# Source of the zero operand in the Vector engine's ReLU-and-sum of the layer products

A Trainium2 kernel in raw Bass, reviewed for correctness before it was run.

## The reference

~~~python
import numpy as np
import jax
import jax.numpy as jnp
def _softmax(x, axis=-1):
    return jax.nn.softmax(x, axis=axis)
def _gelu(x):
    return jax.nn.gelu(x, approximate=True)
def _silu(x):
    return jax.nn.silu(x)
def _sigmoid(x):
    return jax.nn.sigmoid(x)
def _layernorm(x, axis=-1, eps=1e-05):
    m = jnp.mean(x, axis=axis, keepdims=True)
    v = jnp.var(x, axis=axis, keepdims=True)
    return (x - m) / jnp.sqrt(v + eps)
def _scatter_add(tgt, idx, src, axis=0):
    return tgt.at[idx].add(src)
def _segment_sum(src, seg, n):
    return jax.ops.segment_sum(src, seg, n)
kernel_name = 'mk_dlrm_tower_d1_rec_r8_147a77'
def setup_inputs(seed: int=0):
    np.random.seed(seed)
    _w = jnp.asarray
    def _rec_inputs():
        import jax
        import jax.numpy as jnp
        _tk = jax.random.key(seed)
        dense_ctx = jax.random.normal(jax.random.fold_in(_tk, 190), (512, 16), jnp.float32)
        ids = jnp.stack([jax.random.randint(jax.random.fold_in(_tk, 200 + f), (512,), 0, v, jnp.int32) for f, v in enumerate([1250, 1250, 12500, 1000, 12500, 1250, 12500, 1000, 1250, 1250, 1250, 12500, 12500, 1250, 12500, 12500])], axis=1)
        tbl_0 = 0.05 * jax.random.normal(jax.random.fold_in(_tk, 500 + 0), (1250, 256), jnp.float32)
        tbl_1 = 0.05 * jax.random.normal(jax.random.fold_in(_tk, 500 + 1), (1250, 256), jnp.float32)
        tbl_2 = 0.05 * jax.random.normal(jax.random.fold_in(_tk, 500 + 2), (12500, 256), jnp.float32)
        tbl_3 = 0.05 * jax.random.normal(jax.random.fold_in(_tk, 500 + 3), (1000, 256), jnp.float32)
        tbl_4 = 0.05 * jax.random.normal(jax.random.fold_in(_tk, 500 + 4), (12500, 256), jnp.float32)
        tbl_5 = 0.05 * jax.random.normal(jax.random.fold_in(_tk, 500 + 5), (1250, 256), jnp.float32)
        tbl_6 = 0.05 * jax.random.normal(jax.random.fold_in(_tk, 500 + 6), (12500, 256), jnp.float32)
        tbl_7 = 0.05 * jax.random.normal(jax.random.fold_in(_tk, 500 + 7), (1000, 256), jnp.float32)
        tbl_8 = 0.05 * jax.random.normal(jax.random.fold_in(_tk, 500 + 8), (1250, 256), jnp.float32)
        tbl_9 = 0.05 * jax.random.normal(jax.random.fold_in(_tk, 500 + 9), (1250, 256), jnp.float32)
        tbl_10 = 0.05 * jax.random.normal(jax.random.fold_in(_tk, 500 + 10), (1250, 256), jnp.float32)
        tbl_11 = 0.05 * jax.random.normal(jax.random.fold_in(_tk, 500 + 11), (12500, 256), jnp.float32)
        tbl_12 = 0.05 * jax.random.normal(jax.random.fold_in(_tk, 500 + 12), (12500, 256), jnp.float32)
        tbl_13 = 0.05 * jax.random.normal(jax.random.fold_in(_tk, 500 + 13), (1250, 256), jnp.float32)
        tbl_14 = 0.05 * jax.random.normal(jax.random.fold_in(_tk, 500 + 14), (12500, 256), jnp.float32)
        tbl_15 = 0.05 * jax.random.normal(jax.random.fold_in(_tk, 500 + 15), (12500, 256), jnp.float32)
        _rk = jax.random.fold_in(_tk, 7)
        W_top1 = 0.125 * jax.random.normal(jax.random.fold_in(_tk, 801), (64, 512), jnp.float32)
        W_top2 = 0.0441942 * jax.random.normal(jax.random.fold_in(_tk, 802), (512, 256), jnp.float32)
        W_top3 = 0.0625 * jax.random.normal(jax.random.fold_in(_tk, 803), (256, 1), jnp.float32)
        b_top1 = jnp.zeros((512,), jnp.float32)
        b_top2 = jnp.zeros((256,), jnp.float32)
        return (dense_ctx, ids, tbl_0, tbl_1, tbl_2, tbl_3, tbl_4, tbl_5, tbl_6, tbl_7, tbl_8, tbl_9, tbl_10, tbl_11, tbl_12, tbl_13, tbl_14, tbl_15, W_top1, b_top1, W_top2, b_top2, W_top3)
    dense_ctx, ids, tbl_0, tbl_1, tbl_2, tbl_3, tbl_4, tbl_5, tbl_6, tbl_7, tbl_8, tbl_9, tbl_10, tbl_11, tbl_12, tbl_13, tbl_14, tbl_15, W_top1, b_top1, W_top2, b_top2, W_top3 = _rec_inputs()
    def _L0_rec_setup():
        import jax, jax.numpy as jnp
        import numpy as np
        B, F, E = (512, 16, 256)
        N_LAYERS = 3
        key = jax.random.key(seed)
        k1, k2, k3 = jax.random.split(key, 3)
        x = jax.random.normal(k1, (B, F, E), dtype=jnp.float32)
        Ws = jax.random.normal(k2, (N_LAYERS, F, F * F), dtype=jnp.float32) * 0.05
        bs = jax.random.normal(k3, (N_LAYERS, F), dtype=jnp.float32) * 0.05
        return {'x': x, 'Ws': Ws, 'bs': bs}
    _L0_rec_all = _L0_rec_setup()
    _L0_rec_in = {k: v for k, v in _L0_rec_all.items() if k in ('Ws', 'bs')}
    del _L0_rec_all
    return {'dense_ctx': dense_ctx, 'ids': ids, 'tbl_0': tbl_0, 'tbl_1': tbl_1, 'tbl_2': tbl_2, 'tbl_3': tbl_3, 'tbl_4': tbl_4, 'tbl_5': tbl_5, 'tbl_6': tbl_6, 'tbl_7': tbl_7, 'tbl_8': tbl_8, 'tbl_9': tbl_9, 'tbl_10': tbl_10, 'tbl_11': tbl_11, 'tbl_12': tbl_12, 'tbl_13': tbl_13, 'tbl_14': tbl_14, 'tbl_15': tbl_15, 'W_top1': W_top1, 'b_top1': b_top1, 'W_top2': W_top2, 'b_top2': b_top2, 'W_top3': W_top3, 'L0_rec_Ws': _L0_rec_in['Ws'], 'L0_rec_bs': _L0_rec_in['bs']}
def reference(dense_ctx, ids, tbl_0, tbl_1, tbl_2, tbl_3, tbl_4, tbl_5, tbl_6, tbl_7, tbl_8, tbl_9, tbl_10, tbl_11, tbl_12, tbl_13, tbl_14, tbl_15, W_top1, b_top1, W_top2, b_top2, W_top3, L0_rec_Ws, L0_rec_bs):
    import jax
    import jax.numpy as jnp
    def _L0_rec_ref(x, Ws, bs):
        import jax, jax.numpy as jnp
        import numpy as np
        B, F, E = (512, 16, 256)
        N_LAYERS = 3
        B_, F_, E_ = x.shape
        n_layers = Ws.shape[0]
        xk = x
        outs = []
        for i in range(n_layers):
            z = jnp.einsum('bfe,bge->bfge', x, xk).reshape(B_, F_ * F_, E_)
            z = jnp.swapaxes(z, 1, 2)
            z = jnp.einsum('bcl,oc->bol', z, Ws[i]) + bs[i][None, :, None]
            z = jax.nn.relu(z)
            z = jnp.sum(z, axis=-1)
            outs.append(z)
            xk = jnp.broadcast_to(z[:, :, None], (B_, F_, E_))
        return jnp.concatenate(outs, axis=1)
    e = jnp.stack([tbl_0[ids[:, 0]], tbl_1[ids[:, 1]], tbl_2[ids[:, 2]], tbl_3[ids[:, 3]], tbl_4[ids[:, 4]], tbl_5[ids[:, 5]], tbl_6[ids[:, 6]], tbl_7[ids[:, 7]], tbl_8[ids[:, 8]], tbl_9[ids[:, 9]], tbl_10[ids[:, 10]], tbl_11[ids[:, 11]], tbl_12[ids[:, 12]], tbl_13[ids[:, 13]], tbl_14[ids[:, 14]], tbl_15[ids[:, 15]]], axis=1)
    z = _L0_rec_ref(e, L0_rec_Ws, L0_rec_bs)
    z = z.reshape(z.shape[0], -1)
    h = jnp.concatenate([z, dense_ctx], axis=1)
    h = jnp.maximum(h @ W_top1 + b_top1, 0.0)
    h = jnp.maximum(h @ W_top2 + b_top2, 0.0)
    y = h @ W_top3
    return y
_drawn_inputs = setup_inputs
def setup_inputs(seed=0):
    import zlib
    import numpy as np
    out = dict(_drawn_inputs(seed))
    spreads = {'b_top1': (0.0, 2.0), 'b_top2': (0.0, 2.0)}
    factors = {'dense_ctx': 8.0}
    for name, (base, spread) in spreads.items():
        noise = np.random.default_rng([zlib.crc32(name.encode()), seed]).standard_normal(out[name].shape)
        drawn = base * np.exp(spread * noise) if base else spread * noise
        out[name] = jnp.asarray(drawn.astype(out[name].dtype))
    for name, factor in factors.items():
        out[name] = (out[name] * factor).astype(out[name].dtype)
    return out
~~~

## The kernel before

This version passed the check below.

~~~python
from contextlib import ExitStack
import numpy as np
import concourse.bass as bass
from concourse import mybir
F32 = mybir.dt.float32
I32 = mybir.dt.int32
ACT = mybir.ActivationFunctionType
ALU = mybir.AluOpType
AX = mybir.AxisListType
B, F, E = 512, 16, 256
P = 128
GB = P // F
NT = 4
TR = P // NT
UB = NT * GB
UC = UB * F
NU = B // UB
NV = 4
EC = E // P
PAIRS = F * (F - 1) // 2
QB = GB // 2
YC = QB * PAIRS
NS = NU + 1
H1, H2 = 512, 256
HC1, HC2 = H1 // P, H2 // P
VOCAB = [1250, 1250, 12500, 1000, 12500, 1250, 12500, 1000, 1250, 1250, 1250, 12500, 12500, 1250,
         12500, 12500]
FIRST_PAIR = {8: 0, 4: 64, 2: 96, 1: 112}
POOL_RECT = (5, 8)
POOL_ENDS = {0: (2, 8), 1: (3, 8), 2: (4, 8), NU - 2: (8, 8), NU - 1: (8, 8)}
ACT_SHARES = [GB, GB - 1, GB, GB - 1]
ACT_SHARE = {NU - 5: 7, NU - 4: 6, NU - 3: 3, NU - 2: 2, NU - 1: 4, NU: 2}
ROWS = 80
MLP = [(0, 8), (8, 5), (13, 3)]
MLP_RESULTS = (1, HC1, HC2, 1)
MLP_ORDER = [(0, 0), (0, 1), (1, 0), (0, 2), (1, 1), (0, 3), (1, 2), (1, 3),
             (2, 0), (2, 1), (2, 2), (2, 3)]
def pool_rect(n):
    return POOL_ENDS.get(n, POOL_RECT) if isinstance(n, int) else POOL_RECT
def dve_rects(n):
    a, b = pool_rect(n)
    left = [(8, a, 8, 0, 8)] if a < 8 else []
    left += [(8, 0, a, b, 8)] if b < 8 else []
    quarter = [(2, 0, 2, 0, 2)]
    return ([(4, 0, 4, 0, 4)], [(1, 0, 1, 0, 1)]) + ((left, quarter) if left else (quarter, []))
def mlp_done(k, phase):
    return sum(MLP_RESULTS[p] for _, p in MLP_ORDER[:MLP_ORDER.index((k, phase))])
def act_share(s, slot=None):
    return ACT_SHARES[slot] if slot is not None else ACT_SHARE.get(s, ACT_SHARES[s % NV])
def dve_sums(s):
    return sum(act_share(k) < GB for k in range(s))
def build(nc, table, ids, vocab, ident, mask_g, mask_j, spread0, spread1, sel, w0, w1a, w2a, w2b, bias,
          w1, b1, w2, b2, w3, dense, out):
    ctx = ExitStack()
    with ctx:
        def sb(name, shape, dt=F32):
            return ctx.enter_context(nc.sbuf_tensor(name, shape, dt))
        def pb(name, shape):
            return ctx.enter_context(nc.psum_tensor(name, shape, F32))
        def sem(name):
            return ctx.enter_context(nc.semaphore(name))
        ids_sb = sb("ids_sb", [P, B // GB], I32)
        vocab_sb = sb("vocab_sb", [P, 3])
        idf = sb("idf", [P, B // GB])
        idneg = sb("idneg", [P, B // GB])
        idx = sb("idx", [P, B // GB], I32)
        X = sb("X", [P, NV, NT, E])
        XT = sb("XT", [P, NV, EC, UC])
        XX = sb("XX", [P, 2, EC, UC])
        PR = sb("PR", [P, 2, EC, UB, PAIRS])
        U = sb("U", [P, NS, GB, F])
        terms0 = sb("terms0", [P, NU, GB, F + 1])
        z0 = sb("z0", [P, NU * GB])
        zl = sb("zl", [P, NS + 1, GB])
        zl_cols = zl[:].rearrange("q s b -> q (s b)")
        zx = [sb(f"zx{k}", [P, GB, F]) for k in range(2)]
        prod = sb("prod", [P, GB, F, F])
        zeros = sb("zeros", [P, F * F])
        ident_sb = sb("ident_sb", [P, P])
        mask_g_sb = sb("mask_g_sb", [P, F])
        mask_j_sb = sb("mask_j_sb", [P, NT])
        spread_sb = [sb(f"spread{k}_sb", [P, P]) for k in range(2)]
        sel_sb = sb("sel_sb", [P, 4, ROWS])
        w0_sb = sb("w0_sb", [P, EC, TR])
        w1a_sb = sb("w1a_sb", [P, EC, TR])
        w2a_sb = sb("w2a_sb", [P, EC, TR])
        w2b_sb = sb("w2b_sb", [P, EC, TR])
        bias_sb = sb("bias_sb", [P, 3])
        bias2 = sb("bias2", [P, 1])
        w1_sb = sb("w1_sb", [P, H1])
        b1_sb = sb("b1_sb", [P, HC1])
        w2_sb = sb("w2_sb", [P, HC1, H2])
        b2_sb = sb("b2_sb", [P, HC2])
        w3_sb = sb("w3_sb", [P, HC2])
        zj = sb("zj", [P, 3, B])
        H = sb("H", [P, B])
        h1 = sb("h1", [P, HC1, B])
        h2 = sb("h2", [P, HC2, B])
        y_sb = sb("y_sb", [1, B])
        T = pb("T", [P, 2, EC, UC])
        Y = pb("Y", [P, 2, 512])
        YD = pb("YD", [P, 512])
        ZB = pb("ZB", [P, 512])
        zb = ZB[:, 0:GB * F].rearrange("q (b g) -> q b g", b=GB)
        mask_g_ps = ZB[:, GB * F:GB * F + F]
        ids_in = sem("ids_in")
        consts_in = sem("consts_in")
        weights_in = sem("weights_in")
        dense_in = sem("dense_in")
        index_ready = sem("index_ready")
        dve_step = sem("dve_step")
        bias2_ready = sem("bias2_ready")
        first_rows = [sem(f"first_rows{g}") for g in range(NT)]
        gathered = [sem(f"gathered{v}") for v in range(NV)]
        half_transposed = sem("half_transposed")
        half_ready = sem("half_ready")
        transposed = sem("transposed")
        xt_ready = sem("xt_ready")
        xx_ready = sem("xx_ready")
        dve_products = sem("dve_products")
        pool_products = sem("pool_products")
        yd_ready = sem("yd_ready")
        yd_read = sem("yd_read")
        y_ready = sem("y_ready")
        y_summed = sem("y_summed")
        mask_ready = sem("mask_ready")
        z0_ready = sem("z0_ready")
        zx_ready = sem("zx_ready")
        zb_ready = sem("zb_ready")
        prod_ready = sem("prod_ready")
        tail_prod = sem("tail_prod")
        act_summed = sem("act_summed")
        dve_summed = sem("dve_summed")
        zj_ready = sem("zj_ready")
        h_cleared = sem("h_cleared")
        mlp_psum = sem("mlp_psum")
        mlp_sbuf = sem("mlp_sbuf")
        stored = sem("stored")
        def wait(eng, s, value):
            if not isinstance(value, int) or value > 0:
                eng.wait_ge(s, value)
        def steps(engine, body):
            for v in range(NV):
                body(0, v)
            with engine.Fori(1, NU // NV - 1) as i:
                for v in range(NV):
                    body(i, v)
            for v in range(NV):
                body(NU // NV - 1, v)
        def mlp_psum_tiles(k, phase):
            w = MLP[k][1] * UB
            def split(tiles, n):
                return [tiles[c * len(tiles) // n][:, c % (n // len(tiles)) * w:
                                                   (c % (n // len(tiles)) + 1) * w]
                        for c in range(n)], True
            if k == 0:
                tiles = [([YD[0:ROWS, 2 * P:2 * P + w]], False),
                         ([YD[:, 2 * P:2 * P + w]] * HC1, False),
                         ([T[:, 1, c, 0:w] for c in range(HC2)], False),
                         ([Y[0:1, 0, 0:w]], False)]
            elif k == 1:
                tiles = [([T[0:ROWS, 0, 0, 0:w]], False), split([T[:, 0, 0, :], T[:, 0, 1, :]], HC1),
                         split([T[:, 1, 0, :]], HC2), ([T[0:1, 0, 0, 0:w]], False)]
            else:
                tiles = [([ZB[0:ROWS, 0:w]], False),
                         ([Y[:, 0, 0:w], Y[:, 1, 0:w], T[:, 0, 0, 0:w], T[:, 0, 1, 0:w]], False),
                         ([T[:, 1, c, 0:w] for c in range(HC2)], False), ([YD[0:1, 0:w]], False)]
            return tiles[phase]
        def samples_of(s):
            return QB if isinstance(s, int) and s == NU else GB
        def stage_bias(s):
            return bias_sb[:, 2:3] if isinstance(s, int) and s == NU else bias_sb[:, 1:2]
        def slot_of(n, v):
            return None if isinstance(n, int) else (v - 2) % NV
        def rows_of(v, i):
            return 16 * NT * (i + 1 - (v == 0))
        def before(n, limit):
            return not isinstance(n, int) or n < limit
        def after(n, limit):
            return not isinstance(n, int) or n >= limit
        block = ctx.enter_context(nc.Block())
        @block.sync
        def _(sp):
            sp.dma_start(ids_sb[:], ids).then_inc(ids_in, 16)
            sp.dma_start(vocab_sb[:], vocab).then_inc(ids_in, 16)
            for tile, src in ((ident_sb, ident), (w0_sb, w0), (w1a_sb, w1a), (w2a_sb, w2a), (w2b_sb, w2b),
                              (bias_sb, bias), (mask_g_sb, mask_g), (mask_j_sb, mask_j),
                              (spread_sb[0], spread0), (spread_sb[1], spread1)):
                sp.dma_start(tile[:], src).then_inc(consts_in, 16)
            for tile, src in ((sel_sb, sel), (w1_sb, w1), (b1_sb, b1), (w2_sb, w2), (b2_sb, b2),
                              (w3_sb, w3)):
                sp.dma_start(tile[:], src).then_inc(weights_in, 16)
            sp.wait_ge(h_cleared, 1)
            sp.dma_start(H[96:96 + F, :], dense).then_inc(dense_in, 16)
            sp.wait_ge(mlp_sbuf, mlp_done(2, 3) + 1)
            sp.dma_start(out, y_sb[:]).then_inc(stored, 16)
            sp.wait_ge(stored, 16)
        HALF = UC // 2
        first_T = [T[:, 0, :, 0:HALF], Y[:, :, 0:HALF]]
        def multiply(eng, out, x0, x1, rect):
            h, f0, f1, g0, g1 = rect
            first = FIRST_PAIR[h]
            out = out[:, :, first:first + F // 2 * h].rearrange("q n (k f g) -> q n k f g", f=h,
                                                                g=h)
            if (f0, f1, g0, g1) == (0, h, 0, h):
                out = out.rearrange("q n k f g -> q n k (f g)")
            else:
                out = out[:, :, 0, f0:f1, g0:g1]
            x0 = x0.rearrange("q (n f x) -> q n f x", f=2 * h, x=1)[:, :, f0:f1, :]
            x1 = x1.rearrange("q (n x g) -> q n x g", g=2 * h, x=1)[:, :, :, h + g0:h + g1]
            shape = [P, x0.shape[1], f1 - f0, g1 - g0]
            return eng.tensor_tensor(out, x0.broadcast_to(shape), x1.broadcast_to(shape), ALU.mult)
        def multiply_unit(eng, v, rect):
            x = XT[:, v, :, :].rearrange("q c n -> q (c n)")
            x0 = x if eng is nc.gpsimd else T[:, v % 2, :, :].rearrange("q c n -> q (c n)")
            return multiply(eng, PR[:, v % 2, :, :, :].rearrange("q c b s -> q (c b) s"), x0, x,
                            rect)
        def multiply_half(half, c, rect):
            return multiply(nc.vector, PR[:, 0, c, half * UB // 2:(half + 1) * UB // 2, :],
                            first_T[half][:, c, :], XT[:, 0, c, half * HALF:(half + 1) * HALF],
                            rect)
        @block.gpsimd
        def _(pool):
            pool.wait_ge(index_ready, 1)
            def gather(n):
                wait(pool, transposed, n - NV + 1)
                wait(pool, gathered[n % NV], rows_of(n % NV, n // NV - 1))
                for g in range(NT):
                    pool.indirect_dma_start(
                        out=X[:, n % NV, g, :], out_offset=None, in_=table,
                        in_offset=bass.IndirectOffsetOnAxis(
                            ap=idx[:, NT * n + g:NT * n + g + 1], axis=0),
                    ).then_inc(gathered[n % NV] if n else first_rows[g], 16)
            gather(0)
            gather(1)
            gather(2)
            for n in range(NU):
                pool.wait_ge(xt_ready, n + 1)
                wait(pool, y_ready, 2 * (n - 1))
                a, b = pool_rect(n)
                multiply_unit(nc.gpsimd, n % NV, (8, 0, a, 0, b)).then_inc(pool_products, 1)
                if 1 <= n < NU - 2:
                    gather(n + 2)
        @block.scalar
        def _(act):
            def fill(n, v):
                act.wait_ge(transposed, n + 1)
                wait(act, dve_products, n - NV + 1)
                wait(act, pool_products, n - NV + 1)
                wait(act, yd_ready, n - NV + 2)
                act.activation(XT[:, v, :, :], T[:, v % 2, :, :], ACT.Copy).then_inc(xt_ready, 1)
            def square(n, v):
                act.wait_ge(xt_ready, n + 1)
                wait(act, yd_ready, n - 1)
                act.activation(XX[:, v % 2, :, :], XT[:, v, :, :], ACT.Square)\
                    .then_inc(xx_ready, 1)
            def read_yd(n):
                act.wait_ge(yd_ready, n + 1)
                act.activation(terms0[:, bass.ds(n, 1), :, 0:F], YD[:, 0:P], ACT.Relu,
                               bias=bias_sb[:, 0:1]).then_inc(yd_read, 1)
                act.activation(U[:, bass.ds(n, 1), :, :], YD[:, P:2 * P], ACT.Copy)\
                    .then_inc(yd_read, 1)
            def sum_y(n):
                for r in range(2):
                    act.wait_ge(y_ready, 2 * n + r + 1)
                    for b in range(QB):
                        y = Y[:, r, b * PAIRS:(b + 1) * PAIRS]
                        last = act.activation(
                            y, y, ACT.Relu, bias=bias2[:], scale=2.0,
                            accum_out=terms0[:, bass.ds(n, 1), r * QB + b, F:F + 1])
                last.then_inc(y_summed, 1)
            def sum_prod(s, slot=None):
                for b in range(act_share(s, slot)):
                    q = prod[:, b, :, :]
                    last = act.activation(q, q, ACT.Relu, bias=stage_bias(s),
                                          accum_out=zl[:, bass.ds(s + 1, 1), b:b + 1])
                last.then_inc(act_summed, 1)
            def mlp(k, phase, chunks=None):
                psum, whole = mlp_psum_tiles(k, phase)
                u0, nu = MLP[k]
                cols = slice(u0 * UB, (u0 + nu) * UB)
                size = MLP_RESULTS[phase]
                for c in chunks or range(size):
                    act.wait_ge(mlp_psum, mlp_done(k, phase) + (size if whole else c + 1))
                    if phase == 0:
                        ins = act.activation(H[0:ROWS, cols], psum[c], ACT.Copy)
                    elif phase == 1:
                        ins = act.activation(h1[:, c, cols], psum[c], ACT.Relu,
                                             bias=b1_sb[:, c:c + 1])
                    elif phase == 2:
                        ins = act.activation(h2[:, c, cols], psum[c], ACT.Relu,
                                             bias=b2_sb[:, c:c + 1])
                    else:
                        ins = act.activation(y_sb[:, cols], psum[c], ACT.Copy)
                    ins.then_inc(mlp_sbuf, 1)
            for h, filled, copied in ((0, half_transposed, half_ready), (1, transposed, xt_ready)):
                act.wait_ge(filled, 1)
                act.activation(XT[:, 0, :, h * HALF:(h + 1) * HALF], first_T[h], ACT.Copy)\
                    .then_inc(copied, 1)
            square(0, 0)
            act.wait_ge(consts_in, 16 * 10)
            act.wait_ge(bias2_ready, 1)
            def step(i, v):
                n = NV * i + v
                if before(n, NU - 1):
                    fill(n + 1, (v + 1) % NV)
                if after(n, 1):
                    read_yd(n - 1)
                if isinstance(n, int) and n == NU - 3:
                    act.wait_ge(weights_in, 16 * 6)
                    mlp(0, 0)
                if isinstance(n, int) and n > NU - 3:
                    mlp(0, 1, [n - (NU - 2)])
                if before(n, NU - 1):
                    square(n + 1, (v + 1) % NV)
                if after(n, 1):
                    sum_y(n - 1)
                if after(n, 2):
                    act.wait_ge(prod_ready, n - 1)
                    sum_prod(n - 2, slot_of(n, v))
            steps(nc.scalar, step)
            read_yd(NU - 1)
            mlp(0, 1, [2])
            sum_y(NU - 1)
            act.wait_ge(yd_ready, NU + 1)
            act.activation(U[:, NU, 0:QB, :], YD[:, P:P + QB * F], ACT.Copy).then_inc(yd_read, 1)
            mlp(0, 1, [3])
            mlp(1, 0)
            act.wait_ge(prod_ready, NU - 1)
            sum_prod(NU - 2)
            mlp(0, 2, [0])
            act.wait_ge(tail_prod, 1)
            sum_prod(NU - 1)
            mlp(0, 2, [1])
            mlp(1, 1)
            mlp(0, 3)
            act.wait_ge(tail_prod, 2)
            sum_prod(NU)
            mlp(1, 2)
            mlp(1, 3)
            for phase in range(4):
                mlp(2, phase)
        @block.vector
        def _(dve):
            chain = [0]
            def link(ins):
                chain[0] += 1
                ins.then_inc(dve_step, 1)
                dve.wait_ge(dve_step, chain[0])
            dve.wait_ge(ids_in, 32)
            link(dve.tensor_scalar(idneg[:], ids_sb[:], 0.0, vocab_sb[:, 0:1], ALU.is_lt, ALU.mult))
            link(dve.tensor_tensor(idf[:], ids_sb[:], idneg[:], ALU.add))
            link(dve.tensor_scalar(idneg[:], idf[:], 0.0, vocab_sb[:, 1:2], ALU.max, ALU.min))
            dve.tensor_scalar(idx[:], idneg[:], vocab_sb[:, 2:3], None, ALU.add)\
                .then_inc(index_ready, 1)
            dve.memset(H[:], 0.0).then_inc(h_cleared, 1)
            link(dve.memset(zeros[:], 0.0))
            link(dve.memset(zl[:, 0, :], 0.0))
            dve.wait_ge(consts_in, 16 * 10)
            dve.tensor_scalar(bias2[:], bias_sb[:, 0:1], 2.0, None, ALU.mult)\
                .then_inc(bias2_ready, 1)
            def spread(dst, src):
                dve.tensor_tensor(dst[:], src.broadcast_to([P, GB, F]),
                                  mask_g_ps.rearrange("q (x g) -> q x g", x=1)
                                  .broadcast_to([P, GB, F]), ALU.mult).then_inc(zx_ready, 1)
            def sum_z0(s):
                dve.wait_ge(yd_read, 2 * s + 2)
                dve.wait_ge(y_summed, s + 1)
                dve.tensor_reduce(z0[:, bass.ds(s * GB, GB)],
                                  terms0[:, bass.ds(s, 1), :, :], axis=AX.X, op=ALU.add)\
                    .then_inc(z0_ready, 1)
            def spread_z0(s):
                wait(dve, zb_ready, s)
                dve.wait_ge(z0_ready, s + 1)
                spread(zx[0], z0[:, bass.ds(s * GB, GB)].rearrange("q (b x) -> q b x", x=1))
            def wait_zl(s, i=None, v=None):
                wait(dve, act_summed, s)
                if isinstance(s, int):
                    wait(dve, dve_summed, dve_sums(s))
                else:
                    first = dve_sums(NV + v - 2)
                    each = sum(share < GB for share in ACT_SHARES)
                    dve.wait_ge(dve_summed, each * i + (first - each))
            def spread_zl(s, i=None, v=None):
                wait_zl(s, i, v)
                spread(zx[1], zl[:, bass.ds(s, 1), :].rearrange("q x b -> q b x"))
            def outer(s, b0, b1):
                nb = b1 - b0
                return dve.tensor_tensor(
                    prod[:, b0:b1, :, :],
                    U[:, bass.ds(s, 1), b0:b1, :].rearrange("q x b f -> q b f x")
                    .broadcast_to([P, nb, F, F]),
                    zb[:, b0:b1, :].rearrange("q b (x g) -> q b x g", x=1)
                    .broadcast_to([P, nb, F, F]), ALU.mult)
            def sum_prod(s, slot=None):
                dve.wait_ge(prod_ready, s + 1)
                for b in range(act_share(s, slot), samples_of(s)):
                    q = prod[:, b, :, :].rearrange("q f g -> q (f g)")
                    last = dve.scalar_tensor_tensor(
                        out=q, in0=q, scalar=stage_bias(s), in1=zeros[:], op0=ALU.add,
                        op1=ALU.max, accum_out=zl_cols[:, bass.ds((s + 1) * GB + b, 1)])
                last.then_inc(dve_summed, 1)
            def spread_all(k, l):
                u0, nu = MLP[k]
                nu -= l == 2 and u0 + nu == NU
                src = z0[:, u0 * GB:(u0 + nu) * GB] if l == 0 else \
                    zl[:, u0 + l:u0 + l + nu, :].rearrange("q s b -> q (s b)")
                dve.tensor_tensor(
                    zj[:, l, u0 * UB:(u0 + nu) * UB].rearrange("q (n j b) -> q n j b", n=nu, j=NT),
                    src.rearrange("q (n x b) -> q n x b", n=nu, x=1).broadcast_to([P, nu, NT, GB]),
                    mask_j_sb[:].rearrange("q (x j y) -> q x j y", x=1, y=1)
                    .broadcast_to([P, nu, NT, GB]), ALU.mult).then_inc(zj_ready, 1)
            def spread_last():
                dve.tensor_tensor(
                    zj[:, 2, (NU - 1) * UB:].rearrange("q (j h b) -> q j h b", j=NT, h=2),
                    zl[:, NS, 0:QB].rearrange("q (x y b) -> q x y b", x=1, y=1)
                    .broadcast_to([P, NT, 2, QB]),
                    mask_j_sb[:].rearrange("q (j x y) -> q j x y", x=1, y=1)
                    .broadcast_to([P, NT, 2, QB]), ALU.mult).then_inc(zj_ready, 1)
            def products(v, rects):
                for rect in rects:
                    last = multiply_unit(nc.vector, v, rect)
                return last
            def step(i, v):
                n = NV * i + v
                if isinstance(n, int) and n == 0:
                    for h, copied in ((0, half_ready), (1, xt_ready)):
                        dve.wait_ge(copied, 1)
                        for c in range(EC):
                            for rect in sum(dve_rects(0), []):
                                last = multiply_half(h, c, rect)
                    last.then_inc(dve_products, 1)
                    return
                dve.wait_ge(xt_ready, n + 1)
                wait(dve, y_ready, 2 * (n - 1))
                if isinstance(n, int) and n == NU - NV:
                    for l in range(3):
                        spread_all(0, l)
                rects = dve_rects(n)
                products(v, rects[0])
                if after(n, 2):
                    sum_z0(n - 2)
                products(v, rects[1])
                if after(n, 2):
                    spread_z0(n - 2)
                    spread_zl(n - 2, i, v)
                last = products(v, rects[2])
                if not rects[3]:
                    last.then_inc(dve_products, 1)
                if after(n, 2):
                    dve.wait_ge(zb_ready, n - 1)
                    outer(n - 2, 0, GB).then_inc(prod_ready, 1)
                if rects[3]:
                    products(v, rects[3]).then_inc(dve_products, 1)
                if after(n, 2) and act_share(n - 2, slot_of(n, v)) < GB:
                    sum_prod(n - 2, slot_of(n, v))
            dve.wait_ge(mask_ready, 1)
            steps(nc.vector, step)
            sum_z0(NU - 2)
            spread_z0(NU - 2)
            spread_zl(NU - 2)
            for l in range(3):
                spread_all(1, l)
            dve.wait_ge(zb_ready, NU - 1)
            outer(NU - 2, 0, GB).then_inc(prod_ready, 1)
            sum_prod(NU - 2)
            for s in range(NU - 1, NS):
                if s < NU:
                    sum_z0(s)
                spread_zl(s)
                if s < NU:
                    spread_z0(s)
                else:
                    dve.wait_ge(yd_read, 2 * NU + 1)
                if s == NU:
                    for l in range(3):
                        spread_all(2, l)
                dve.wait_ge(zb_ready, s + 1)
                outer(s, 0, act_share(s)).then_inc(tail_prod, 1)
                outer(s, act_share(s), samples_of(s)).then_inc(prod_ready, 1)
                sum_prod(s)
            wait_zl(NS)
            spread_last()
        @block.tensor
        def _(pe):
            def transpose(n, i, v):
                pe.wait_ge(gathered[v], rows_of(v, i))
                wait(pe, xt_ready, n - 1)
                wait(pe, dve_products, n - 1)
                for j in range(NT):
                    for c in range(EC):
                        last = pe.transpose(T[:, v % 2, c, j * P:(j + 1) * P],
                                            X[:, v, j, c * P:(c + 1) * P], ident_sb[:])
                last.then_inc(transposed, 1)
            def small(cols, terms):
                terms = [(w, s, c) for w, s in terms for c in range(EC)]
                for k, (w, s, c) in enumerate(terms):
                    for j in range(NT):
                        last = pe.matmul(YD[TR * j:TR * j + TR, cols:cols + P], w[:, c, :],
                                         s[:, c, j * P:(j + 1) * P], start=k == 0,
                                         stop=k == len(terms) - 1)
                return last
            def squares_and_u(n, v):
                pe.wait_ge(xt_ready, n + 1)
                pe.wait_ge(xx_ready, n + 1)
                wait(pe, yd_read, 2 * n)
                if isinstance(n, int) and n == NU - 4:
                    pe.wait_ge(weights_in, 16 * 6)
                    pe.wait_ge(dense_in, 16)
                    mlp(0, 0)
                if isinstance(n, int) and n > NU - 4:
                    pe.wait_ge(mlp_sbuf, n - (NU - 4))
                    mlp(0, 1, [n - (NU - 3)])
                small(0, [(w0_sb, XX[:, v % 2, :, :])])
                terms = [(w1a_sb, XT[:, v, :, :])]
                if after(n, 1):
                    terms.append((w2a_sb, XT[:, (v - 1) % NV, :, :]))
                small(P, terms).then_inc(yd_ready, 1)
            def contract(n, parity, banks=range(2)):
                pe.wait_ge(dve_products, n + 1)
                pe.wait_ge(pool_products, n + 1)
                wait(pe, y_summed, n)
                for r in banks:
                    for c in range(EC):
                        for j in range(NT):
                            b = GB * j + QB * r
                            last = pe.matmul(
                                Y[TR * j:TR * j + TR, r, 0:YC], w0_sb[:, c, :],
                                PR[:, parity, c, b:b + QB, :].rearrange("q b s -> q (b s)"),
                                start=c == 0, stop=c == EC - 1)
                    last.then_inc(y_ready, 1)
            def last_u():
                terms = [(w, c, b) for c in range(EC) for w, b in ((w2b_sb, 0), (w2a_sb, QB))]
                for k, (w, c, b) in enumerate(terms):
                    for j in range(NT):
                        first = j * P + b * F
                        last = pe.matmul(YD[TR * j:TR * j + TR, P:P + QB * F], w[:, c, :],
                                         XT[:, NV - 1, c, first:first + QB * F], start=k == 0,
                                         stop=k == len(terms) - 1)
                last.then_inc(yd_ready, 1)
            def spread_last_rows():
                pe.wait_ge(zx_ready, 2 * NU + 1)
                pe.wait_ge(prod_ready, NU)
                for k in range(2):
                    last = pe.matmul(zb[:, 0:QB, :], spread_sb[k][:],
                                     zx[1][:, QB * k:QB * (k + 1), :], start=k == 0, stop=k == 1)
                last.then_inc(zb_ready, 1)
            def spread_rows(s, layers):
                pe.wait_ge(zx_ready, 2 * s + len(layers))
                wait(pe, prod_ready, s)
                for k in layers:
                    last = pe.matmul(zb, spread_sb[k][:], zx[k][:],
                                     start=k == layers[0], stop=k == layers[-1])
                last.then_inc(zb_ready, 1)
            def mlp(k, phase, chunks=None):
                psum, _ = mlp_psum_tiles(k, phase)
                u0, nu = MLP[k]
                cols = slice(u0 * UB, (u0 + nu) * UB)
                if phase == 0:
                    ends = u0 + nu == NU
                    for l in range(3):
                        pe.wait_ge(zj_ready, 3 * k + l + 1)
                        n = (nu - (ends and l == 2)) * UB
                        last = pe.matmul(psum[0][:, 0:n], sel_sb[:, l, :],
                                         zj[:, l, u0 * UB:u0 * UB + n], start=l == 0,
                                         stop=l == 2 and not ends)
                    if ends:
                        pe.wait_ge(zj_ready, 3 * k + 4)
                        out_h = psum[0][:, (nu - 1) * UB:].rearrange("q (j h b) -> q j h b", j=NT,
                                                                     h=2)
                        in_h = zj[:, 2, (NU - 1) * UB:].rearrange("q (j h b) -> q j h b", j=NT, h=2)
                        for h, k_sel in ((0, 3), (1, 2)):
                            last = pe.matmul(out_h[:, :, h, :], sel_sb[:, k_sel, :],
                                             in_h[:, :, h, :], start=False, stop=h == 1)
                    last.then_inc(mlp_psum, 1)
                elif phase == 1:
                    pe.wait_ge(mlp_sbuf, mlp_done(k, 0) + 1)
                    for c in chunks or range(HC1):
                        pe.matmul(psum[c], w1_sb[:, c * P:(c + 1) * P], H[:, cols], start=True,
                                  stop=True).then_inc(mlp_psum, 1)
                elif phase == 2:
                    for c in chunks or range(HC2):
                        for q in range(HC1):
                            pe.wait_ge(mlp_sbuf, mlp_done(k, 1) + q + 1)
                            last = pe.matmul(psum[c], w2_sb[:, q, c * P:(c + 1) * P],
                                             h1[:, q, cols], start=q == 0, stop=q == HC1 - 1)
                        last.then_inc(mlp_psum, 1)
                else:
                    for c in range(HC2):
                        pe.wait_ge(mlp_sbuf, mlp_done(k, 2) + c + 1)
                        last = pe.matmul(psum[0], w3_sb[:, c:c + 1], h2[:, c, cols], start=c == 0,
                                         stop=c == HC2 - 1)
                    last.then_inc(mlp_psum, 1)
            pe.wait_ge(consts_in, 16 * 10)
            pe.matmul(mask_g_ps, ident_sb[:], mask_g_sb[:], start=True, stop=True)\
                .then_inc(mask_ready, 1)
            for h, filled in enumerate((half_transposed, transposed)):
                for j in range(NT // 2):
                    g = NT // 2 * h + j
                    pe.wait_ge(first_rows[g], 16)
                    for c in range(EC):
                        last = pe.transpose(first_T[h][:, c, j * P:(j + 1) * P],
                                            X[:, 0, g, c * P:(c + 1) * P], ident_sb[:])
                last.then_inc(filled, 1)
            transpose(1, 0, 1)
            def step(i, v):
                n = NV * i + v
                if after(n, 1) and before(n, NU - 1):
                    transpose(n + 1, i + (v + 1) // NV, (v + 1) % NV)
                if isinstance(n, int) and n == 2:
                    spread_rows(0, [0, 1])
                if after(n, 1):
                    contract(n - 1, (v - 1) % 2, [0])
                if after(n, 3):
                    spread_rows(n - 2, [0, 1])
                if after(n, 1):
                    contract(n - 1, (v - 1) % 2, [1])
                squares_and_u(n, v)
            steps(nc.tensor, step)
            contract(NU - 1, 1, [0])
            spread_rows(NU - 2, [0, 1])
            contract(NU - 1, 1, [1])
            wait(pe, yd_read, 2 * NU)
            pe.wait_ge(mlp_sbuf, HC1)
            mlp(0, 1, [3])
            last_u()
            mlp(1, 0)
            mlp(0, 2, [0])
            spread_rows(NU - 1, [0, 1])
            mlp(0, 2, [1])
            mlp(1, 1)
            mlp(0, 3)
            spread_last_rows()
            mlp(1, 2)
            mlp(1, 3)
            pe.wait_ge(prod_ready, NS)
            for phase in range(4):
                mlp(2, phase)
def layout(inputs):
    f32 = np.float32
    a = {k: np.asarray(v) for k, v in inputs.items()}
    p = np.arange(P)
    first = np.concatenate([[0], np.cumsum(VOCAB)[:-1]])
    vocab = np.stack([np.tile(v, GB) for v in (np.array(VOCAB), np.array(VOCAB) - 1, first)],
                     axis=1).astype(f32)
    def halves(low, high):
        w = np.zeros((EC, P, TR), f32)
        for at, l in ((0, low), (F, high)):
            if l is not None:
                w[:, :, at:at + F] = a["L0_rec_Ws"][l].T.reshape(EC, P, F)
        return w.transpose(1, 0, 2)
    row, tile = p % TR, p // TR
    same = tile[:, None] == tile[None, :]
    low = row < F
    sel = np.zeros((P, 4, ROWS), f32)
    for at, l, rows in ((0, 0, low), (1, 1, low), (2, 2, ~low), (3, 2, low)):
        sel[p[rows], at, 32 * l + row[rows] % F] = 1
    bs = a["L0_rec_bs"]
    w1 = np.zeros((P, H1), f32)
    for l in range(4):
        w1[32 * l:32 * l + F] = a["W_top1"][F * l:F * l + F]
    return {
        "table": np.concatenate([a[f"tbl_{f}"] for f in range(F)], axis=0),
        "ids": a["ids"].reshape(B // GB, P).T, "vocab": vocab,
        "ident": np.eye(P, dtype=f32),
        "mask_g": (row[:, None] % F == np.arange(F)).astype(f32),
        "mask_j": (tile[:, None] == np.arange(NT)).astype(f32),
        "spread0": (same & low[:, None] & low[None, :]).astype(f32),
        "spread1": (same & low[:, None] & ~low[None, :]).astype(f32),
        "sel": sel,
        "w0": halves(0, 0), "w1a": halves(1, None), "w2a": halves(None, 2),
        "w2b": halves(2, None),
        "bias": np.stack([np.tile(np.concatenate([bs[l], bs[h]]), NT)
                          for l, h in ((0, 0), (1, 2), (2, 2))], axis=1),
        "w1": w1, "b1": a["b_top1"].reshape(H1 // P, P).T,
        "w2": a["W_top2"].reshape(H1 // P, P, H2).transpose(1, 0, 2),
        "b2": a["b_top2"].reshape(H2 // P, P).T,
        "w3": a["W_top3"].reshape(H2 // P, P).T,
        "dense": a["dense_ctx"].T,
    }
def kernel(**inputs):
    import concourse.bacc as bacc
    from concourse.bass_utils import run_bass_kernel_spmd
    nc = bacc.Bacc("TRN2", target_bir_lowering=False, num_devices=1)
    arrays, args = {}, {}
    for name, v in layout(inputs).items():
        v = np.ascontiguousarray(v)
        arrays[f"in_{name}"] = v
        args[name] = nc.dram_tensor(f"in_{name}", v.shape, mybir.dt.from_np(v.dtype),
                                    kind="ExternalInput").ap()
    out = nc.dram_tensor("out_0", (1, B), F32, kind="ExternalOutput").ap()
    build(nc, out=out, **args)
    r = run_bass_kernel_spmd(nc, [arrays], core_ids=[0])
    return r.results[0]["out_0"].reshape(B, 1)
~~~

## The change

The Vector engine's share of the layer ReLU-and-sum computes max(product + bias, 0) with an accumulated row sum, and needs a zero tensor as its second stream. The change drops the 256-column SBUF tile `zeros`. It clears one spare column of the PSUM bank `ZB` and broadcasts that column over the 256 elements. This frees SBUF, shortens the initial memset to one column, and leaves the instruction with a single SBUF tensor input, so it no longer competes with GpSimd for the shared SBUF read port.

~~~diff
--- before.py
+++ after.py
@@ -74,9 +74,8 @@
         zl = sb("zl", [P, NS + 1, GB])
         zl_cols = zl[:].rearrange("q s b -> q (s b)")
         zx = [sb(f"zx{k}", [P, GB, F]) for k in range(2)]
         prod = sb("prod", [P, GB, F, F])
-        zeros = sb("zeros", [P, F * F])
         ident_sb = sb("ident_sb", [P, P])
         mask_g_sb = sb("mask_g_sb", [P, F])
         mask_j_sb = sb("mask_j_sb", [P, NT])
         spread_sb = [sb(f"spread{k}_sb", [P, P]) for k in range(2)]
@@ -102,8 +101,9 @@
         YD = pb("YD", [P, 512])
         ZB = pb("ZB", [P, 512])
         zb = ZB[:, 0:GB * F].rearrange("q (b g) -> q b g", b=GB)
         mask_g_ps = ZB[:, GB * F:GB * F + F]
+        zero_ps = ZB[:, GB * F + F:GB * F + F + 1]
         ids_in = sem("ids_in")
         consts_in = sem("consts_in")
         weights_in = sem("weights_in")
         dense_in = sem("dense_in")
@@ -353,9 +353,9 @@
             link(dve.tensor_scalar(idneg[:], idf[:], 0.0, vocab_sb[:, 1:2], ALU.max, ALU.min))
             dve.tensor_scalar(idx[:], idneg[:], vocab_sb[:, 2:3], None, ALU.add)\
                 .then_inc(index_ready, 1)
             dve.memset(H[:], 0.0).then_inc(h_cleared, 1)
-            link(dve.memset(zeros[:], 0.0))
+            link(dve.memset(zero_ps, 0.0))
             link(dve.memset(zl[:, 0, :], 0.0))
             dve.wait_ge(consts_in, 16 * 10)
             dve.tensor_scalar(bias2[:], bias_sb[:, 0:1], 2.0, None, ALU.mult)\
                 .then_inc(bias2_ready, 1)
@@ -396,9 +396,9 @@
                 dve.wait_ge(prod_ready, s + 1)
                 for b in range(act_share(s, slot), samples_of(s)):
                     q = prod[:, b, :, :].rearrange("q f g -> q (f g)")
                     last = dve.scalar_tensor_tensor(
-                        out=q, in0=q, scalar=stage_bias(s), in1=zeros[:], op0=ALU.add,
+                        out=q, in0=q, scalar=stage_bias(s), in1=zero_ps.broadcast_to([P, F * F]), op0=ALU.add,
                         op1=ALU.max, accum_out=zl_cols[:, bass.ds((s + 1) * GB + b, 1)])
                 last.then_inc(dve_summed, 1)
             def spread_all(k, l):
                 u0, nu = MLP[k]
~~~

## The check

The check is the build for the chip, then a run in the instruction-level simulator with its race detector on. The run must end, and the outputs must be finite and agree with the reference within bounds. The ways it can end:

A. it passes
B. a data race: two accesses to the same memory (SBUF, PSUM or DRAM) that nothing orders, a PSUM bank conflict among them
C. a semaphore race: a wait that different increments can meet, or an increment or clear that is not ordered with a wait and can change what the wait sees
D. deadlock or hang: instructions wait on each other for ever, whether the build finds the cycle, the simulator stops, or the run times out
E. NaN or inf turns up in an output or on the way
F. wrong values: finite, but they differ from the reference by more than the check allows
G. a read of memory that was never written or still holds another tile's data, or an access out of bounds
H. the build refuses the kernel: no space, an operand or instruction that the hardware rules do not allow, or a check of the builder such as low-precision accumulation
I. the chip stops the program with an error

## The review, before the run

**What moved.** `ZB` is one bank of 512 fp32 columns. `zb` takes columns 0..127, `mask_g_ps` takes 128..143 and `zero_ps` is column 144, so no bytes overlap. The Vector engine now touches `ZB` at two new kinds of place: the memset, and every `sum_prod`. The old ordering never had to cover either. The Trainium skill's PSUM page puts the hazard at bank and 32-partition quadrant, not at address. The kernel itself follows that rule: `first_T` puts the second half in `Y`, and the `whole` flag makes ScalarE wait for all chunks of a shared bank.

**Steady state.** `sum_prod(s)` runs after `outer(s)`, which waited for `zb_ready` s+1, so `spread_rows(s)` is complete. The next PE write is `spread_rows(s+1)`, which waits for `zx_ready` 2s+4. The second of those increments comes from `spread_zl(s+1)`, behind `wait_zl(s+1)`. That waits for `dve_summed` to cover every k < s+1. In the loop, with v=0 and i=1, the wait value is 2·1+(1−2)=1, which equals `dve_sums(2)`. This is ordered and safe. `spread_last_rows` waits for `zx_ready` 33, behind `wait_zl(16)`, and is also safe.

**Start.** The Vector engine runs `link(dve.memset(zero_ps, 0.0))`, and its increment goes to `dve_step`, which only the Vector engine waits on. PE runs `pe.matmul(mask_g_ps, ident_sb[:], mask_g_sb[:], start=True, stop=True)` after only `consts_in` 160. The memset follows `ids_in`, four index operations and the `H` memset. `h_cleared` is raised before it, and `bias2_ready`, raised after it, is awaited by ScalarE only. `mask_ready` runs from PE to the Vector engine, and the Vector engine waits on it long after the memset. So two engines write all four quadrants of one bank with no edge in either direction. The old memset was to SBUF and needed none.

**End.** PE waits for `prod_ready` NS=17 and then runs `mlp(2, 0)` into `ZB[0:ROWS, 0:w]`, with w=96 and 80 partitions. The seventeenth increment is on `outer(16, 2, 4)`, which precedes `sum_prod(16)`. `zj_ready` 7, 8 and 9 come from `spread_all(2, l)`, issued before that `outer`. So the first three selection matmuls may run while `sum_prod(16)` reads column 144 for samples 2 and 3. Only the final pair waits for `zj_ready` 10, which follows `wait_zl(NS)`. The intervening `mlp(1, 2)` and `mlp(1, 3)` depend on ScalarE, which waited for `tail_prod` 2, the first `outer` piece. They carry no edge from the Vector engine's sums. `prod_ready` 17 used to be enough because `outer` was the last reader of the bank.

**Other checks.**
- The data survives: the skill's PSUM page says a starting matmul clears written-bits, not bytes. `mask_g_ps` already relies on this across all `spread_rows`.
- Initialisation covers 128 partitions by one column, and the broadcast reads only that column.
- Operand rules: one PSUM tensor input, fp32, and an SBUF pointer scalar. The size-1 dimension broadcasts to 256 as elsewhere in the kernel.
- ScalarE reads `ZB` only in `mlp(2, 0)`, after PE's final pair, and so after the Vector engine's sums.
- Semaphore counts are unchanged: the memset is still one linked step, and `dve_summed`, `prod_ready` and `zj_ready` are untouched. No new deadlock is possible.
- Numerics are identical: max against the same 0.0.
- SBUF use falls by 1 KiB per partition, and PSUM stays at eight banks.

**Least trust.** The unordered pair at the start, memset against mask matmul, is reached first. The `mlp(2, 0)` pair at the end is the second. The change could still pass if the detector compares only bytes, or only accesses that overlap in simulated time.

Chances: A 13%, B 80%, C 1%, D 1%, E 1%, F 1%, G 1%, H 2%, I 0%.

Forecast: B

## The result

The version failed with a data race.

~~~text
PsumBankConflict: PSUM bank conflict (core 0): PE WRITE(ZB) and the earlier DVE WRITE(ZB) both use PSUM bank 7, partitions 0-31, and nothing orders them: the earlier instruction is DVE instruction #6 and engine PE is only synchronized with DVE instructions through #0. Two engines may not access one 2048-byte PSUM bank within the same 32-partition quadrant at the same time, reads included and whether or not their bytes overlap (here partitions 0-127 on DVE and 0-127 on PE): the bank is one single-ported RAM per partition and the hardware does not arbitrate. On trn2 the NEFF runs to completion and NRT reports TRAINIUM_NC_ERROR_TYPE_PSUM_COLLISION (NRT_EXEC_COMPLETED_WITH_ERR, code 1004), a colliding read can return corrupted data and a colliding Activation or DVE write is mostly dropped; measured for every pairing of a PE write, an Activation read or write and a DVE read or write in one block, clean across quadrants and across banks. Order the two with a semaphore wait, or put them on different banks. (neuron-cc's scheduler fences such pairs, in a pass concourse does not run; Tile serializes the accesses to each PSUM bank.)
Prior Instruction I-1203 : DVE Memset out=[dt.float32@ZB_set+144:[[512, 128], [1, 1]]] mode=Const constant=0  update:S[dve_step]++1
Current Instruction I-1611 :  PE Matmult wait:S[consts_in]>=160 out=[dt.float32@ZB_set+128:[[512, 128], [1, 16]]] in=[dt.float32@mask_g_sb_set:[[16, 128], [1, 16]], dt.float32@ident_sb_set:[[128, 128], [1, 128]]] start_tensor_calc=True stop_tensor_calc=True tile_size=(128, 128) tile_position=(0, 0)  update:S[mask_ready]++1
~~~

## Why

**The fault.** The change moves the constant zero from SBUF into PSUM: `zero_ps = ZB[:, GB * F + F:GB * F + F + 1]`. With GB = 8 and F = 16 that is column 144, just past `mask_g_ps` at columns 128 to 143. The bytes are disjoint but the bank is the same, and PSUM ordering is owed per bank and quadrant.

**How the message comes about.** The Vector engine's instructions run in this order:
1. three linked index operations;
2. the write of `idx`;
3. the memset of `H`;
4. `link(dve.memset(zero_ps, 0.0))`.

Counted from one, the memset is the sixth, which fits "DVE instruction #6". Its increment goes to `dve_step`, and only the Vector engine waits on that semaphore.

PE's first instruction is the mask matmul into `mask_g_ps`, behind `pe.wait_ge(consts_in, 16 * 10)`. SP's ten constant DMAs raise `consts_in`, and SP issues them before its own `h_cleared` wait. PE has therefore learnt nothing of the Vector engine, which the tool states as "only synchronized with DVE instructions through #0". The reverse edge is missing too: the Vector engine waits for `mask_ready` only after the memset. The two printed instructions write `ZB_set+144` and `ZB_set+128` over 128 partitions, with no order between them. Before the change the memset went to SBUF and needed no such order.

**A second place, not reached by the run.** Before `mlp(2, 0)` writes `ZB[0:ROWS, 0:w]`, PE waits for `prod_ready` at NS = 17. That increment is on the last `outer`, which precedes `sum_prod(16)`. `sum_prod(16)` now reads `zero_ps` for samples 2 and 3. The three `zj_ready` increments that the first selection matmuls need come earlier still. By the code, this pair is also unordered.

**Repair.** None is shown. One that keeps the PSUM column is two waits (not run):
- `pe.wait_ge(bias2_ready, 1)` before the mask matmul. That increment follows the linked memset on the Vector engine and needs `ids_in`, `consts_in` and the Vector engine's own earlier steps, nothing from PE, so it closes no cycle. ScalarE already waits on the same semaphore, and a second waiter takes nothing from it.
- `pe.wait_ge(dve_summed, dve_sums(NS))` before the final `for phase in range(4):`. The value is 11: stages 1, 3, 5, 7 and 9, plus 11 to 16. The last increment is that of `sum_prod(16)`, which waits for nothing from `mlp(2, ...)`.

By the code these order both pairs. The first wait alone would leave the pair at `mlp(2, 0)` unordered.

Moving `zero_ps` to a bank of its own is not available, because `T`, `Y`, `YD` and `ZB` fill all eight. Restoring the SBUF `zeros` tile gives back the version that passed. An SBUF column of shape `[P, 1]`, broadcast the same way, would also keep `ZB` out of it (not run), but gives up the single SBUF input.

**Not settled.** The run stopped at the first conflict. The values of the new `scalar_tensor_tensor` form, the end pair and any speed gain are untested. Whether the two writes overlapped in time is not shown either.

## On a chip

It can do harm on a chip. The Trainium skill's PSUM page says that two engines on one bank and quadrant at once raise `PSUM_COLLISION`, that a colliding VectorE write is mostly dropped and that colliding reads mostly get wrong data, so `zero_ps` could stay uncleared or the last sums could be wrong. Whether the accesses would meet in time on a given run is not shown.

## The review in hindsight

The forecast was right, and the printed pair is the one the review ranked first. The deciding step was to ask who waits on the memset's semaphore: "its increment goes to `dve_step`, which only the Vector engine waits on", set against PE's sole wait on `consts_in`. It treated the bank and quadrant as the unit, although columns 128 to 143 and 144 do not overlap.

The hedge that the detector might compare only bytes, or only overlaps in time, did not hold. The message says "whether or not their bytes overlap" and objects that nothing orders the two.

One small slip is in the steady-state paragraph. It says that the second `zx_ready` increment comes from `spread_zl(s+1)`, but in the tail loop, for stage 15, `spread_zl(s)` is issued before `spread_z0(s)`. The conclusion stands, because PE's wait value needs both increments. The second pair, at `mlp(2, 0)`, still rests on the code alone.

## What to carry to other kernels

When a constant or scratch column moves from SBUF into a spare part of a PSUM bank, every access to it becomes an access to that whole bank in each 32-partition quadrant it touches. List all accesses of every engine that uses the bank and find a semaphore edge for each pair of accesses from different engines, including the initial memset and the last reader. A wait that covered the former last reader, as `prod_ready` did here, may not cover the new one. Free columns in a bank are not free of ordering.
